# A change to a kernel

A Trainium2 kernel in raw Bass. Each change is traced through the code before it is run; then its result is given, and at the end why.

## The inputs

From the reference program:

~~~python
kernel_name = 'mk_macaron_d1_jaxref_r8_ca2da3'
_drawn_inputs = setup_inputs
def setup_inputs(seed: int=0):
    np.random.seed(seed)
    _w = jnp.asarray
    def _L0_attn_setup():
        import jax, jax.numpy as jnp
        import numpy as np
        HEADS = 16
        def _split_heads(t, h):
            b, y, hd = t.shape
            d = hd // h
            return t.reshape(b, y, h, d).transpose(0, 2, 1, 3).reshape(b * h, y, d)
        def _merge_heads(t, b, h):
            bh, y, d = t.shape
            return t.reshape(b, h, y, d).transpose(0, 2, 1, 3).reshape(b, y, h * d)
        key = jax.random.key(seed)
        ks = jax.random.split(key, 5)
        B, S, D = (8, 512, 128)
        scale = 1.0 / np.sqrt(D)
        x = jax.random.normal(ks[0], (B, S, D), dtype=jnp.float32)
        Wq = jax.random.normal(ks[1], (D, D), dtype=jnp.float32) * scale
        Wk = jax.random.normal(ks[2], (D, D), dtype=jnp.float32) * scale
        Wv = jax.random.normal(ks[3], (D, D), dtype=jnp.float32) * scale
        Wo = jax.random.normal(ks[4], (D, D), dtype=jnp.float32) * scale
        return {'x': x, 'Wq': Wq, 'Wk': Wk, 'Wv': Wv, 'Wo': Wo}
    _L0_attn_in = _L0_attn_setup()
    def _L0_ffn_setup():
        import jax, jax.numpy as jnp
        import numpy as np
        B, S, DIM = (4, 256, 128)
        E, K, HID = (8, 2, 512)
        key = jax.random.key(seed)
        ks = jax.random.split(key, 8)
        init = lambda k, sh: jax.random.normal(k, sh, jnp.float32) * 0.02
        return {'x': jax.random.normal(ks[0], (B, S, DIM), jnp.float32), 'gate_w': init(ks[1], (DIM, E)), 'gate_b': jnp.zeros((E,), jnp.float32), 'w1': init(ks[2], (E, DIM, HID)), 'b1': jnp.zeros((E, HID), jnp.float32), 'w2': init(ks[3], (E, HID, DIM)), 'b2': jnp.zeros((E, DIM), jnp.float32), 'ws1': init(ks[4], (DIM, HID)), 'bs1': jnp.zeros((HID,), jnp.float32), 'ws2': init(ks[5], (HID, DIM)), 'bs2': jnp.zeros((DIM,), jnp.float32)}
    _L0_ffn_in = _L0_ffn_setup()
    _d = {'L0_attn_x': _L0_attn_in['x'], 'L0_attn_Wq': _L0_attn_in['Wq'], 'L0_attn_Wk': _L0_attn_in['Wk'], 'L0_attn_Wv': _L0_attn_in['Wv'], 'L0_attn_Wo': _L0_attn_in['Wo'], 'L0_ffn_gate_w': _L0_ffn_in['gate_w'], 'L0_ffn_gate_b': _L0_ffn_in['gate_b'], 'L0_ffn_w1': _L0_ffn_in['w1'], 'L0_ffn_b1': _L0_ffn_in['b1'], 'L0_ffn_w2': _L0_ffn_in['w2'], 'L0_ffn_b2': _L0_ffn_in['b2'], 'L0_ffn_ws1': _L0_ffn_in['ws1'], 'L0_ffn_bs1': _L0_ffn_in['bs1'], 'L0_ffn_ws2': _L0_ffn_in['ws2'], 'L0_ffn_bs2': _L0_ffn_in['bs2']}
    _x0 = _d['L0_attn_x']
    _d['L0_attn_x'] = jax.random.normal(jax.random.fold_in(jax.random.key(seed), 1), (32, 256, 128), dtype=_x0.dtype)
    del _x0
    return _d
def setup_inputs(seed=0):
    import zlib
    import numpy as np
    out = dict(_drawn_inputs(seed))
    spreads = {'L0_ffn_gate_b': (0.0, 0.1),
     'L0_ffn_b1': (0.0, 0.416),
     'L0_ffn_b2': (0.0, 0.1),
     'L0_ffn_bs1': (0.0, 0.317),
     'L0_ffn_bs2': (0.0, 0.1)}
    factors = {}
    for name, (base, spread) in spreads.items():
        noise = np.random.default_rng([zlib.crc32(name.encode()), seed]).standard_normal(out[name].shape)
        drawn = base * np.exp(spread * noise) if base else spread * noise
        out[name] = jnp.asarray(drawn.astype(out[name].dtype))
    for name, factor in factors.items():
        out[name] = (out[name] * factor).astype(out[name].dtype)
    return out
~~~

## The kernel

This version passes the check below. Parts that the changes do not touch are left out, as marked.

~~~python
from contextlib import ExitStack
import numpy as np
import concourse.bass as bass
from concourse import mybir
F32 = mybir.dt.float32
BF16 = mybir.dt.bfloat16
I32 = mybir.dt.int32
ALU = mybir.AluOpType
ACT = mybir.ActivationFunctionType
AX = mybir.AxisListType
P = 128
HEAD = 8
EPS = 1e-5
BIG = 3.0e38
TILES = 8
HALF = TILES // 2
SEQS = TILES // 2
CHUNK = TILES * P
BT = 4
BLOCK = BT * P
STEPS = 8
RING = 4
AHEAD = 5
# ... lines 24 to 28 left out
def macaron_block(nc, x, wq, wk, wv, wo, gate_w, gate_b, w1, b1, w2, b2, ws1, bs1, ws2, bs2, out):
    batch, seq, dim = x.shape
    experts, _, hidden = w1.shape
    HC = hidden // P
    NX = experts + 1
# ... lines 34 to 37 left out
    per_group = chunks // groups
    gtok = tokens // groups
    SHARED = gtok // BLOCK
    ROUTED = (2 * gtok - experts) // BLOCK + experts
    NB = per_group * STEPS
    LATE = (0, 0, 0, 2)
    ROUTED_AT = [NB - ROUTED - late for late in LATE]
# ... lines 45 to 49 left out
    SROW = DUMMY + BLOCK
    NR = SROW + gtok
    NE = 4 * NB + 8
    K2 = 2 * TILES
    E_BASE = float(np.exp(1.0))
    EXP_BASE = float(np.exp(1.0 / np.sqrt(HEAD)))
    with ExitStack() as ctx:
# ... lines 57 to 113 left out
        first = sb("first", [P, TILES])
        oh = sb("oh", [P, 2, TILES, experts])
        assign = sb("assign", [P, TILES, experts], BF16)
        asum = sb("asum", [P, experts], BF16)
        arow = sb("arow", [P, experts])
# ... lines 119 to 134 left out
        gram = sb("gram", [P, SEQS, P])
# ... lines 136 to 168 left out
        c1 = psum("c1", [P, SEQS, P])
        xload = [sem(f"xload{i}") for i in range(per_group + 1)]
        wload = [sem(f"wload{i}") for i in range(2)]
        w_hi, w_lo = sem("w_hi"), sem("w_lo")
# ... lines 173 to 186 left out
        gate_done, assign_ready, rank_done = sem("gate_done"), sem("assign_ready"), sem("rank_done")
        dlog_ready, edl_ready, idx_ready = sem("dlog_ready"), sem("edl_ready"), sem("idx_ready")
        scattered, shared_stored = [[sem(f"{what}{i}") for i in range(2)] for what in ("scattered", "shared_stored")]
# ... lines 190 to 198 left out
        def norm_count(L, s, which):
            if L < 2:
                return s + L * per_group
# ... lines 202 to 212 stand in the diff
                return dict(tail, combine0=5, combine1=6, combine2=6, stats0=7, norm0=8, gram=8, ga=9, scores=10, turn0a=9,
                            turn0b=10, soft1=10, soft2=12, ct=13, weff=13, out=14, stats1=14, norm1=15, turn1=15, split=15,
# ... lines 215 to 221 stand in the diff
            at = plan(L, s)
            halves = [[] for _ in range(2 * STEPS)]
            for name, part in parts:
                if name in at:
# ... lines 226 to 238 stand in the diff
        def parity(L, s):
            return (s + 1) % 2 if L == 0 else 0
        def wait_apart(eng, sem, value):
            eng.wait_ge(sem, value)
            eng.sem_inc(passed, 1)
        def batch(s):
            return range(2 * s, 2 * s + 2)
        def look_up(eng, table, n, most):
            return nc.values_load(table[0:1, bass.ds(n, 1)], engines=[eng.engine], min_val=0, max_val=most,
                                  skip_runtime_bounds_check_because="the table is built from counts that bound its values")
        def first_buffer(L):
            return (L * per_group) - 2
        def buffer_free(eng, sems, per_stage, L, s):
            if L == 0:
                if s >= 2:
                    eng.wait_ge(sems[parity(L, s)], per_stage + (0 if parity(L, s) else 16))
            else:
                eng.wait_ge(sems[0], s * per_stage + (first_buffer(L) * per_stage + 16))
        block = ctx.enter_context(nc.Block())
        @block.sync
        def _(sp):
# ... lines 260 to 262 left out
            sp.sem_inc(shared_stored[0], 16)
            def load_x(c):
                sp.dma_start(X[:, c * TILES:(c + 1) * TILES, :].rearrange("p (b j) d -> p b j d", b=SEQS),
                             x_v[c]).then_inc(xload[min(c, per_group)], 16)
            def load_expert(n):
                e = SH if n == 0 else n - 1
                if n >= 2:
                    sp.wait_ge(w_lo, 2 * (n - 1))
                sp.dma_start(wst[:, n % 2, 0, :], ws1 if e == SH else w1[e]).then_inc(wload[n % 2], 16)
                sp.dma_start(wst[:, n % 2, 1, :].rearrange("p (j d) -> p j d", j=HC),
                             (ws2 if e == SH else w2[e]).rearrange("(j p) d -> p j d", p=P)).then_inc(wload[n % 2], 16)
            def store_shared(L, s):
                wait_apart(sp, split_lo, s + (L * per_group + 1))
                row = s * CHUNK + ((L * NR) + SROW)
                sp.dma_start(xbuf[bass.ds(row, CHUNK), :].rearrange("(p t) d -> p t d", t=TILES),
                             xhl[:, parity(L, s), :, :]).then_inc(shared_stored[parity(L, s)], 16)
# ... lines 279 to 290 left out
            def pad_slots(L):
                sp.wait_ge(table_ready, L + 1)
                for e in range(experts):
                    row = look_up(sp, padrow, e, 4 * NR - BLOCK)
                    sp.dma_start(xbuf[bass.ds(row, BLOCK), :].rearrange("(p j) d -> p j d", j=BT), zero[:, :, :])\
                        .then_inc(padded, 16)
                sp.wait_ge(padded, 16 * experts * (L + 1))
            def fetch_shared(L, s):
                row = s * CHUNK
                if isinstance(s, int) and row >= (SHARED - LATE[L - 2]) * BLOCK:
                    row += (NB - SHARED) * BLOCK
# ... lines 302 to 311 left out
            for c in range(per_group):
                load_x(c)
                if c == 0:
# ... lines 315 to 319 left out
                    sp.dma_start(b1row[experts * HC:NX * HC, :], bs1.rearrange("(j p) -> j p", p=P)).then_inc(aload, 16)
                    sp.dma_start(b2row[0:experts, :], b2).then_inc(aload, 16)
                    sp.dma_start(b2row[experts:NX, :], bs2.rearrange("(a d) -> a d", a=1)).then_inc(aload, 16)
            load_expert(0)
            load_expert(1)
            for c in range(per_group, chunks):
                load_x(c)
            sp.wait_ge(const_ready, 1)
# ... lines 328 to 334 stand in the diff
                        load_expert(n + 2)
                if s == 1:
                    for i in range(2):
                        sp.wait_ge(shared_stored[i], 16 + (0 if i else 16))
                    sp.wait_ge(const_ready, 2)
# ... lines 340 to 354 stand in the diff
                for u in range(STEPS):
                    n = s * STEPS + ((L - 1) * NB + u)
                    if L >= 2 and first and u == 1:
# ... lines 358 to 376 stand in the diff
                sp.wait_ge(y_stored[t], 16 * (NB // RING * 4 + 1))
            for s in range(per_group):
# ... lines 379 to 383 left out
            for t in range(RING):
                sp.wait_ge(block_in[t], 16 * (NB // RING * 4 + 1 + (t < AHEAD - RING)))
        @block.gpsimd
        def _(pool):
# ... lines 388 to 402 left out
            put(pool.memset(asum[:, :], 0.0))
            put(pool.memset(rtab[:, :], DUMMY))
            put(pool.iota(rev[:, :], [[-1, experts]], base=experts, channel_multiplier=0, allow_small_or_imprecise_dtypes=True))
            put(pool.iota(ecap[:, :], [[CAP, experts]], base=0, channel_multiplier=0, allow_small_or_imprecise_dtypes=True))
            put(pool.iota(nidx[:, :], [[1, RT]], base=0, channel_multiplier=0, allow_small_or_imprecise_dtypes=True))
            pool.wait_ge(pool_order, order[0])
            for g in range(4):
                early = SHARED - LATE[g]
                put(pool.iota(rtab[:, g * NB:g * NB + early], [[BLOCK, early]], base=g * NR + SROW, channel_multiplier=0))
                if LATE[g]:
                    put(pool.iota(rtab[:, (g + 1) * NB - LATE[g]:(g + 1) * NB], [[BLOCK, LATE[g]]],
                                  base=g * NR + SROW + early * BLOCK, channel_multiplier=0))
            for m in (idf, idb):
                put(pool.affine_select(out=m[:, :], in_=m[:, :], compare_op=ALU.not_equal, fill=1.0, base=0,
                                       pattern=[[-1, P]], channel_multiplier=1))
            put(pool.affine_select(out=upper[:, :], in_=upper[:, :], compare_op=ALU.is_ge, fill=1.0, base=0,
                                   pattern=[[-1, P]], channel_multiplier=1))
            put(pool.affine_select(out=tri[:, :, :], in_=tri[:, :, :], compare_op=ALU.is_ge, fill=0.0, base=0,
                                   pattern=[[1, experts], [-1, experts]], channel_multiplier=0))
            mk = mask[:, :].rearrange("p (k i) -> p k i", i=HEAD)
            put(pool.affine_select(out=mk, in_=mk, compare_op=ALU.is_ge, fill=0.0, base=0,
                                   pattern=[[-HEAD, P // HEAD], [0, HEAD]], channel_multiplier=1))
            pool.wait_ge(pool_order, order[0])
            pool.affine_select(out=mk, in_=mk, compare_op=ALU.is_ge, fill=0.0, base=HEAD - 1,
                               pattern=[[HEAD, P // HEAD], [0, HEAD]], channel_multiplier=-1).then_inc(const_ready, 1)
            pool.dma_start(xbuf[DUMMY:DUMMY + BLOCK, :].rearrange("(p j) d -> p j d", j=BT), zero[:, :, :]).then_inc(scattered[0], 16)
            pool.sem_inc(combined, FREE)
            def root(n):
                pool.wait_ge(var_ready, n + 1)
                pool.tensor_tensor(rstd[:, :], ve[:, :], mhalf[:, :], ALU.pow).then_inc(rstd_ready, 1)
            def gate_exp(r):
                pool.wait_ge(dlog_ready, r + 1)
                pool.tensor_tensor(edl[:, :], ebase[:, :], dlog[:, :], ALU.pow).then_inc(edl_ready, 1)
# ... lines 436 to 439 left out
            def scatter(r, par, rows=range(K2)):
                if rows[0] == 0:
                    pool.wait_ge(split_lo, r + 1)
                    wait_apart(pool, idx_ready, r + 1)
                for a in rows:
                    pool.indirect_dma_start(xbuf[:, :], bass.IndirectOffsetOnAxis(idx[:, par, a:a + 1], 0),
                                            xhl[:, par, a % TILES, :], None).then_inc(scattered[par], 16)
            def gather(L, s, par=0, rows=range(K2)):
# ... lines 448 to 453 left out
                    wait_apart(pool, gidx_ready, k + 1)
                for a in rows:
# ... lines 456 to 470 stand in the diff
                pool.wait_ge(table_ready, L - 1)
                for t in range(RING):
                    late = 1 if t >= RING - LATE[L - 2] else 0
                    pool.wait_ge(y_stored[t], 16 * (NB // RING * (L - 1) + 1 - late))
# ... lines 475 to 482 stand in the diff
                head_exp((L - 2) * per_group)
                gather(L, 1, 0, part(0, 1))
                root(norm_count(L, 0, 1))
                gather(L, 1, 0, part(1, 8))
# ... lines 487 to 497 stand in the diff
                    if not last:
                        gather(L, s + 1, 0, part(1, 8))
                with pool.Fori(1, per_group - 1) as s:
                    rest(s, False)
                rest(per_group - 1, True)
            scatter(4 * per_group - 1, 0)
            gate_exp(4 * per_group - 1)
            outputs_stored(4)
            with pool.Fori(0, per_group) as s:
# ... lines 507 to 510 left out
            pool.wait_ge(scattered[0], 16 + 16 * K2 * first_buffer(4))
        @block.tensor
        def _(pe):
# ... lines 514 to 517 left out
            pe.transpose(c0[:, 3, 0:NX * HC], b1row[:, :], idf[0:NX * HC, 0:NX * HC])
            pe.transpose(c0[:, 3, NX * HC:NX * HC + NX], b2row[:, :], idf[0:NX, 0:NX]).then_inc(wT_ready, 1)
            pe.wait_ge(wT_sb, 5)
            def turn_half(n, h, bank=None):
# ... lines 522 to 524 left out
                for t in range(HALF):
                    last = pe.transpose((bank or c0)[:, t, :], xn[:, h * HALF + t, :], idf[:, :])
                last.then_inc(xn_turned, 1)
            def turn_both(n):
                turn_half(n, 0)
                turn_half(n, 1, c1)
            def gate(n, r):
                pe.wait_ge(xnT_ready, n * 2 + 2)
                for t in range(TILES):
                    last = pe.matmul(c1[:, 0, t * experts:(t + 1) * experts], xnT[:, t * P:(t + 1) * P], gw[:, :],
                                     start=True, stop=True)
                last.then_inc(gate_done, 1)
            def rank(r):
                pe.wait_ge(assign_ready, r + 1)
# ... lines 539 to 541 left out
                for t in range(1, TILES):
                    last = pe.matmul(o[:, t:, :], onesb[:, :], assign[:, 0:TILES - t, :], start=False, stop=t == TILES - 1)
                last.then_inc(rank_done, 1)
            def count(L):
                pe.wait_ge(sums_ready, L + 1)
                pe.matmul(c1[:, 0, 0:experts], onesb[:, :], asum[:, :], start=True, stop=True).then_inc(count_done, 1)
            def att_gram(n, t):
                pe.wait_ge(xn_ready, n + 1)
                for b in range(SEQS):
                    for j in range(2):
                        v = xn[:, 2 * b + j, :]
                        last = pe.matmul(c1[:, b, :], v, v, start=j == 0, stop=j == 1)
                last.then_inc(gram_done, 1)
            def att_product(ready, t, lhsT, rhs, done):
                pe.wait_ge(ready, t + 1)
                for b in range(SEQS):
                    last = pe.matmul(c1[:, b, :], lhsT[:, b, :], rhs, start=True, stop=True)
                last.then_inc(done, 1)
            def att_out(n, t):
                pe.wait_ge(weff_sb, t + 1)
                pe.wait_ge(xnT_ready, n * 2 + 2)
                for h, bank in enumerate((c0, c1)):
                    for a in range(HALF):
                        tile = h * HALF + a
                        last = pe.matmul(bank[:, a, :], xnT[:, tile * P:(tile + 1) * P], weff[:, tile // 2, :],
                                         start=True, stop=True)
                    last.then_inc(att_done, 1)
            def turn_block(n, slot, landed):
                pe.wait_ge(block_in[slot], landed)
                pe.wait_ge(xT_ready, n + FREE)
                for h in range(2):
                    for j in range(BT):
                        last = pe.transpose(tps[:, h, j, :], xin[:, slot, j, h * P:(h + 1) * P], idb[:, :])
                last.then_inc(turned, 1)
# ... lines 576 to 587 left out
            def turn_y(n, u):
                pe.wait_ge(yT_ready, n + (1 + FREE))
                pe.wait_ge(y_ready, n + FREE)
                for t in range(BT):
                    last = pe.transpose(yps[:, t, :], yT[:, u % 2, t * P:(t + 1) * P], idf[:, :])
                last.then_inc(y_turned, 1)
            def down(n, u, e):
                g = u % 2
                pe.wait_ge(yT_ready, n + FREE)
                for j in range(HC):
# ... lines 598 to 603 left out
                    wl = w2l[:, bass.ds(e, 1), j * P:(j + 1) * P].rearrange("p a d -> p (a d)")
                    pe.matmul(ytps[:, :], wh, gh[:, g, j, :], start=j == 0, stop=False)
                    pe.matmul(ytps[:, :], wh, gl[:, g, j, :], start=False, stop=False)
# ... lines 607 to 636 stand in the diff
                    ("turn0a", lambda: turn_half(n0, 0)),
                    ("ga", lambda: att_product(gram_sb, t_, gram, wkT[:, :], a_done)),
# ... lines 639 to 643 left out
                    ("turn1", lambda: turn_both(n1)),
                    ("gate", lambda: gate(n1, s + L * per_group))])
# ... lines 646 to 653 stand in the diff
                    for piece in pieces[2 * u]:
                        piece()
# ... lines 656 to 659 left out
            for L in range(1, 5):
                iterations(pe, L, blocks_and_chunks)
        @block.scalar
        def _(act):
# ... lines 664 to 666 left out
            act.activation(b1t[:, :], c0[:, 3, 0:NX * HC], ACT.Copy).then_inc(wT_sb, 1)
            act.activation(b2t[:, :], c0[:, 3, NX * HC:NX * HC + NX], ACT.Copy).then_inc(wT_sb, 1)
            def weights_high(n):
                e = SH if n == 0 else n - 1
                act.wait_ge(wload[n % 2], 32 * (n // 2 + 1))
                act.activation(w1h[:, e, :], wst[:, n % 2, 0, :], ACT.Copy).then_inc(w_hi, 1)
                act.activation(w2h[:, e, :], wst[:, n % 2, 1, :], ACT.Copy).then_inc(w_hi, 1)
            def split_high(L, s):
                act.wait_ge(xn_ready, norm_count(L, s, 1) + 1)
                buffer_free(act, scattered, 16 * K2, L, s)
                buffer_free(act, shared_stored, 16, L, s)
                act.activation(xhl[:, parity(L, s), :, 0:P], xn[:, :, :], ACT.Copy).then_inc(split_hi, 1)
            def take_xnT(n, h, bank=None):
                act.wait_ge(xn_turned, n * 2 + (h + 2))
                act.activation(xnT[:, h * HALF * P:(h + 1) * HALF * P], (bank or c0)[:, :, :].rearrange("p t d -> p (t d)"), ACT.Copy)\
                    .then_inc(xnT_ready, 1)
            def take(done, t, dst, kept):
                act.wait_ge(done, t + 1)
                act.activation(dst[:, :, :], c1[:, :, :], ACT.Copy).then_inc(kept, 1)
# ... lines 686 to 705 left out
            def hidden_values(n):
                gelus(n, n, (0, 1), SH)
                high(n, n, 0)
                gelus(n, n, (2, 3), SH)
                high(n, n, 1)
            act.sem_inc(xn_turned, 1)
            act.sem_inc(gelu_done, FREE)
# ... lines 713 to 737 stand in the diff
                    ("turn0b", lambda: take_xnT(n0, 1)),
                    ("ct", lambda: take(ct_done, t_, cT, ct_sb)),
                    ("weff", lambda: take(weff_done, t_, weff, weff_sb)),
                    ("turn1", lambda: (take_xnT(n1, 0), take_xnT(n1, 1, c1))),
                    ("split", lambda: split_high(L, s))])
# ... lines 743 to 749 stand in the diff
                    high(n + 2, u + 2, 0)
                    gelus(n + 2, u + 2, (2, 3), e_next)
                    high(n + 2, u + 2, 1)
                    for piece in pieces[2 * u]:
                        piece()
                    take_y(n, u, s * (16 * STEPS // RING) + 16 * ((L - 1) * NB // RING + u // RING + 1))
                    take_yT(n + 1, u + 1, e_down)
                    for piece in pieces[2 * u + 1]:
                        piece()
            for L in range(1, 5):
                iterations(act, L, blocks_and_chunks)
        @block.vector
        def _(dve):
            class Order:
                base, n = 0, 0
            def step(inst):
                Order.n += 1
                inst.then_inc(dve_order, 1)
            def settle():
                dve.wait_ge(dve_order, Order.base + Order.n)
            def weights_low(n):
                e = SH if n == 0 else n - 1
                dve.wait_ge(w_hi, 2 * n + 2)
                dve.tensor_tensor(w1l[:, e, :], wst[:, n % 2, 0, :], w1h[:, e, :], ALU.subtract).then_inc(w_lo, 1)
                dve.tensor_tensor(w2l[:, e, :], wst[:, n % 2, 1, :], w2h[:, e, :], ALU.subtract).then_inc(w_lo, 1)
            def tile_of(c, t):
                return X[:, bass.ds(c * TILES + t, 1), :].rearrange("p a d -> p (a d)")
            def stats(c, n):
                for t in range(TILES):
                    step(dve.bn_stats(st6[:, t, :], tile_of(c, t)))
                wait_apart(dve, dve_order, Order.base + Order.n)
                for t in range(TILES):
                    step(dve.bn_aggr(mv[:, t, :], st6[:, t, :]))
                settle()
                dve.tensor_scalar(ve[:, :], mv[:, :, 1], EPS, None, ALU.add).then_inc(var_ready, 1)
            def normalise(c, n):
                dve.wait_ge(rstd_ready, n + 1)
                dve.wait_ge(xn_turned, n * 2 + 1)
                for t in range(TILES):
                    last = dve.tensor_scalar(xn[:, t, :], tile_of(c, t),
                                             mv[:, t, 0:1], rstd[:, t:t + 1], ALU.subtract, ALU.mult)
                last.then_inc(xn_ready, 1)
            def split_low(L, s):
                par = parity(L, s)
                dve.wait_ge(split_hi, s + (L * per_group + 1))
                dve.tensor_tensor(xhl[:, par, :, P:2 * P], xn[:, :, :], xhl[:, par, :, 0:P], ALU.subtract).then_inc(split_lo, 1)
# ... lines 796 to 799 left out
            def choose(k, src):
                step(dve.reduce_max(m12[:, k, :], src, AX.X))
                settle()
                step(dve.tensor_tensor(cand[:, :, :], src, over_e(m12[:, k, :]), ALU.is_ge))
                settle()
                step(dve.tensor_tensor(cand[:, :, :], cand[:, :, :], over_t(rev[:, :]), ALU.mult))
                settle()
                step(dve.reduce_max(first[:, :], cand[:, :, :], AX.X))
                settle()
                step(dve.tensor_tensor(oh[:, k, :, :], over_t(rev[:, :]), over_e(first[:, :]), ALU.is_equal))
                settle()
            def route(L, s):
                dve.wait_ge(gate_done, s + (L * per_group + 1))
                step(dve.tensor_tensor(lg[:, :, :], c1[:, 0, 0:TILES * experts].rearrange("p (t e) -> p t e", t=TILES),
                                       over_t(gb[:, :]), ALU.add))
                settle()
                choose(0, lg[:, :, :])
                step(dve.scalar_tensor_tensor(lg2[:, :, :], oh[:, 0, :, :], -BIG, lg[:, :, :], ALU.mult, ALU.add))
                settle()
# ... lines 819 to 836 stand in the diff
                settle()
                dve.tensor_scalar(idx[:, parity(L, s), :], here.rearrange("p a k -> p (a k)"), float(L * NR), None, ALU.add)\
                    .then_inc(idx_ready, 1)
            def weights(L, s):
                c = chunk_of(L, s)
                dve.wait_ge(edl_ready, s + (L * per_group + 1))
                step(dve.tensor_scalar(den[:, :], edl[:, :], 1.0, None, ALU.add))
                settle()
                step(dve.reciprocal(rden[:, :], den[:, :]))
                settle()
# ... lines 847 to 849 left out
            TAIL_STEPS = 12 + 5 + 4
            ROUTE_STEPS = 2 * TILES + TAIL_STEPS
            COMBINE_STEPS = 2 * TILES
            ATT_STEPS = 2 * TILES + 6 + 2
            def table(L):
                def bc(ap, n):
                    return ap.unsqueeze(1).to_broadcast([ap.shape[0], n, experts])
                routed = slice(L * NB + ROUTED_AT[L], L * NB + ROUTED_AT[L] + RT)
                dve.wait_ge(count_done, L + 1)
                step(dve.tensor_copy(cnt[:, :], c1[:, 0, 0:experts]))
                step(dve.memset(asum[:, :], 0.0))
                settle()
                step(dve.tensor_scalar(cnt_i[:, :], cnt[:, :], float(BLOCK - 1), None, ALU.add))
                step(dve.tensor_tensor(padf[:, :], cnt[0:1, :], ecap[0:1, :], ALU.add))
                settle()
                step(dve.tensor_scalar(padrow[:, :], padf[:, :], float(L * NR), None, ALU.add))
                step(dve.tensor_scalar(nb_i[:, :], cnt_i[:, :], BLOCK.bit_length() - 1, None, ALU.arith_shift_right))
                settle()
                step(dve.tensor_copy(nb[:, :], nb_i[:, :]))
                settle()
                step(dve.tensor_tensor(cumm[:, :, :], tri[:, :, :], bc(nb[0:1, :], experts), ALU.mult))
                settle()
                step(dve.reduce_sum(cum[:, :], cumm[:, :, :], AX.X))
                settle()
# ... lines 874 to 900 left out
                dve.tensor_tensor(gix[:, g * per_group:(g + 1) * per_group, :].rearrange("p c k -> p (c k)"), allpos, shift[:, :],
                                  ALU.add).then_inc(table_ready, 1)
            TABLE_STEPS = 24
            def note_sums():
                settle()
                dve.tensor_copy(arow[:, 0:1], asum[:, 0:1]).then_inc(sums_ready, 1)
            def combine_choice(L, s, ch, par=0, times=None):
                k = s + (L - 2) * per_group
                c = chunk_of(L, s)
                if ch == 0:
                    dve.wait_ge(gathered[par], (k + 1 if times is None else times) * (16 * K2))
# ... lines 912 to 917 left out
            def combine_shared(L, s):
# ... lines 919 to 922 left out
                dve.scalar_tensor_tensor(xa, ysh[:, :, :], 0.5, xa, ALU.mult, ALU.add).then_inc(combined, 1)
                wait_apart(dve, combined, k + (1 + FREE))
            def att_soft1(t):
                dve.wait_ge(scores_done, t + 1)
                step(dve.tensor_tensor(gm[:, :, :], c1[:, :, :], mask[:, :].unsqueeze(1).to_broadcast([P, SEQS, P]), ALU.mult))
                settle()
                step(dve.reduce_sum(hd[:, :, :], gm[:, :, :].rearrange("p b (k i) -> p b i k", i=HEAD), AX.X))
                settle()
                step(dve.reduce_max(hmx[:, :], hd[:, :, :], AX.X))
                settle()
                dve.tensor_tensor(hd2[:, :, :], hd[:, :, :], hmx[:, :].unsqueeze(2).to_broadcast([P, SEQS, HEAD]), ALU.subtract)\
                    .then_inc(hd_ready, 1)
            def att_soft2(t):
                dve.wait_ge(exp_ready, t + 1)
                step(dve.reduce_sum(hsum[:, :], hex_[:, :, :], AX.X))
                settle()
                step(dve.reciprocal(hrec[:, :], hsum[:, :]))
                settle()
                step(dve.tensor_tensor(hp[:, :, :], hex_[:, :, :], hrec[:, :].unsqueeze(2).to_broadcast([P, SEQS, HEAD]), ALU.mult))
                settle()
                for b in range(SEQS):
                    last = dve.tensor_tensor(prob[:, b, :].rearrange("p (k i) -> p k i", i=HEAD),
                                             mask[:, :].rearrange("p (k i) -> p k i", i=HEAD),
                                             hp[:, b, :].unsqueeze(1).to_broadcast([P, P // HEAD, HEAD]), ALU.mult)
                last.then_inc(prob_ready, 1)
            def att_add(L, s, t):
                c = chunk_of(L, s)
                for h, bank in enumerate((c0, c1)):
                    dve.wait_ge(att_done, t * 2 + (h + 1))
                    xa = X[:, bass.ds(c * TILES + h * HALF, HALF), :]
                    dve.tensor_tensor(xa, bank[:, :, :], xa, ALU.add).then_inc(att_added, 1)
                wait_apart(dve, att_added, t * 2 + 2)
            ATT_STEPS -= 2
# ... lines 956 to 964 left out
                dve.tensor_tensor(gl[:, g, 2:4, :], g32[:, g, 2:4, :], gh[:, g, 2:4, :], ALU.subtract).then_inc(lo_done, 1)
            dve.sem_inc(xT_ready, FREE)
# ... lines 967 to 978 stand in the diff
                    for n in batch(s):
                        weights_low(n)
# ... lines 981 to 1003 stand in the diff
                n0 = norm_count(L, s, 0)
                n1 = norm_count(L, s, 1)
                t_ = s + (L - 2) * per_group
# ... lines 1007 to 1013 stand in the diff
                    ("combine1", lambda: combine_choice(L, s, 1)),
                    ("combine2", lambda: combine_shared(L, s)),
                    ("stats0", lambda: stats(c, n0)),
                    ("count", note_sums),
                    ("table", lambda: table(L - 1)),
                    ("norm0", lambda: normalise(c, n0)),
                    ("soft1", lambda: att_soft1(t_)),
                    ("soft2", lambda: att_soft2(t_)),
                    ("out", lambda: att_add(L, s, t_)),
                    ("stats1", lambda: stats(c, n1)),
                    ("norm1", lambda: normalise(c, n1)),
                    ("split", lambda: split_low(L, s))])
                for u in range(STEPS):
                    n = s * STEPS + ((L - 1) * NB + u)
                    take_xT(n + 3, u + 3)
                    for piece in pieces[2 * u]:
                        piece()
                    split_block(n + 2, u + 2)
                    for piece in pieces[2 * u + 1]:
# ... lines 1033 to 1054 stand in the diff
                combine_choice(5, s, 1, s % 2)
                combine_shared(5, s)
                total += COMBINE_STEPS
# ... lines 1058 to 1075 left out
~~~

## The check

Each version is built for the chip and then run in the instruction-level simulator with its race detector on. The run must end, and the outputs must be finite and agree with the reference within bounds. A version can fail by a data race, a semaphore race, a deadlock, NaN or inf, wrong values, a read of memory that it has not written, or a refusal by the build. The simulator fills memory that was never written with NaN and refuses most reads of bytes that still belong to an earlier tile.

## Change 1, to the kernel above

~~~diff
--- before.py
+++ after.py
@@ -202,11 +202,13 @@
             return s * 2 + (2 * per_group + (L - 2) * 2 * per_group + which)
         def plan(L, s):
             first = isinstance(s, int)
+            if L == 1 and first:
+                return dict(last_norm=0, last_turn=1, last_split=1, last_gate=2, last_expert=8, route=3, rank=4, take_ranks=5, slots=5,
+                            weights=6, count=6, table=7, stats1=9, norm1=11, turn1=13, split=14, gate=15)
             if L == 1:
-                return dict(stats1=0, norm1=2, turn1=4, gate=6, route=7, rank=9, split=10, slots=11, weights=13)
+                return dict(route=0, rank=1, stats1=1, take_ranks=2, slots=2, norm1=3, weights=4, turn1=5, gate=7, split=10)
             if first:
-                tail = dict(route=0, rank=1, slots=2, weights=5) if L > 2 else {}
-                tail.update(count=3, table=4)
+                tail = dict(route=0, rank=1, take_ranks=2, slots=2, weights=5, count=3, table=4)
                 if L == 4:
                     tail.update(weights=10)
                     return dict(tail, combine0=11, combine1=12, combine2=13)
@@ -215,7 +217,7 @@
                             gate=15)
             if L == 4:
                 return dict(combine0=11, combine1=12, combine2=13)
-            return dict(route=0, rank=1, combine0=1, slots=2, combine1=2, combine2=3, stats0=3, weights=4, norm0=4, gram=5,
+            return dict(route=0, rank=1, combine0=1, take_ranks=2, slots=5, combine1=2, combine2=3, stats0=3, weights=6, norm0=4, gram=5,
                         ga=6, scores=7, turn0a=7, turn0b=8, soft1=7, soft2=9, ct=10, weff=11, out=12, stats1=12, norm1=13,
                         turn1=14, split=14, gate=15)
         def place(L, s, parts):
@@ -226,13 +228,10 @@
                     halves[at[name]].append(part)
             return halves
         def tail_of(L, s):
-            if L == 1:
-                return L, s
             return (L - 1, per_group - 1) if isinstance(s, int) else (L, s - 1)
         def iterations(eng, L, body):
-            if L > 1:
-                body(L, 0)
-            with eng.Fori(1 if L > 1 else 0, per_group) as s:
+            body(L, 0)
+            with eng.Fori(1, per_group) as s:
                 body(L, s)
         def chunk_of(L, s):
             return s + (L % groups) * per_group
@@ -328,7 +327,7 @@
             for g in range(1, 4):
                 sp.dma_start(xbuf[g * NR + DUMMY:g * NR + DUMMY + BLOCK, :].rearrange("(p j) d -> p j d", j=BT),
                              zero[:, :, :]).then_inc(zero_ready, 16)
-            for s in range(per_group):
+            for s in range(per_group - 1):
                 store_shared(0, s)
                 for n in batch(s):
                     if n + 2 < NX:
@@ -340,15 +339,13 @@
                     for n in range(RING):
                         load_block(n, n)
             sp.wait_ge(zero_ready, 48)
-            for i in range(2):
-                sp.wait_ge(shared_stored[i], 32 + (0 if i else 16))
             sp.wait_ge(scattered[0], 16)
-            sp.wait_ge(scattered[1], 2 * 16 * K2)
+            sp.wait_ge(shared_stored[1], 32)
             for n in range(RING, AHEAD):
                 load_block(n, n % RING)
             def blocks_and_chunks(L, s):
                 first = isinstance(s, int)
-                if L < 4:
+                if L < 4 and not (L == 1 and first):
                     wait_apart(sp, shared_stored[0], s * 16 + (16 * (first_buffer(L) + 1)))
                 if L >= 2 and not first:
                     fetch_shared(L, s)
@@ -358,19 +355,21 @@
                         for t in range(RING):
                             sp.wait_ge(y_stored[t], 16 * (NB // RING * (L - 1) + 1 + (t < u)))
                         fetch_shared(L, s)
+                    if L == 1 and first and n + AHEAD == (SHARED // per_group) * (per_group - 1):
+                        store_shared(0, per_group - 1)
+                        load_expert(NX - 1)
+                        sp.wait_ge(shared_stored[0], 32 + 16)
                     if u + AHEAD == ROUTED_AT[L - 1]:
-                        if L == 1:
-                            wait_apart(sp, scattered[0], s * (16 * K2) + (16 * K2 * first_buffer(L) + 16))
-                        elif first:
+                        if first:
                             pad_slots(L - 1)
                             sp.wait_ge(scattered[0], 16 * K2 * first_buffer(L) + 16)
+                            sp.wait_ge(scattered[1], 2 * 16 * K2)
                     load_block(n + AHEAD, (u + AHEAD) % RING)
                     store_block(L, s, u)
                 if L < 4:
                     store_shared(L, s)
                 else:
                     store_chunk(L, s)
-            pad_slots(0)
             for L in range(1, 5):
                 iterations(sp, L, blocks_and_chunks)
             for t in range(RING):
@@ -456,15 +455,17 @@
                     pool.indirect_dma_start(yg[:, par, a, :], None, ybuf[L % groups][:, :],
                                             bass.IndirectOffsetOnAxis(gidx[:, par, a:a + 1], 0)).then_inc(gathered[par], 16)
             root(norm_count(0, 0, 1))
-            for s in range(per_group):
+            for s in range(per_group - 1):
                 gate_exp(s)
-                if s < per_group - 1:
-                    root(norm_count(0, s + 1, 1))
-                    scatter(s, parity(0, s))
-            with pool.Fori(0, per_group) as s:
+                root(norm_count(0, s + 1, 1))
+                scatter(s, parity(0, s))
+            gate_exp(per_group - 1)
+            scatter(per_group - 1, 0)
+            root(norm_count(1, 0, 1))
+            with pool.Fori(1, per_group) as s:
+                gate_exp(s + (per_group - 1))
                 root(norm_count(1, s, 1))
                 scatter(s + (per_group - 1), 0)
-                gate_exp(s + per_group)
             def part(a, b):
                 return range(a * K2 // 8, b * K2 // 8)
             def outputs_stored(L):
@@ -475,8 +476,7 @@
             for L in range(2, 4):
                 outputs_stored(L)
                 gather(L, 0)
-                if L > 2:
-                    gate_exp(L * per_group - 1)
+                gate_exp(L * per_group - 1)
                 scatter(L * per_group - 1, 0, part(0, 3))
                 root(norm_count(L, 0, 0))
                 scatter(L * per_group - 1, 0, part(3, 8))
@@ -487,11 +487,10 @@
                 def rest(s, last):
                     r = s + (L * per_group - 1)
                     gate_exp(r)
-                    scatter(r, 0, part(0, 2))
                     root(norm_count(L, s, 0))
-                    scatter(r, 0, part(2, 5))
+                    scatter(r, 0, part(0, 4))
                     head_exp(s + (L - 2) * per_group)
-                    scatter(r, 0, part(5, 8))
+                    scatter(r, 0, part(4, 8))
                     if not last:
                         gather(L, s + 1, 0, part(0, 1))
                     root(norm_count(L, s, 1))
@@ -607,30 +606,31 @@
                     last = pe.matmul(ytps[:, :], wl, gh[:, g, j, :], start=False, stop=j == HC - 1)
                 last.then_inc(down_done, 1)
             pe.sem_inc(down_done, FREE)
-            for s in range(per_group):
+            for s in range(per_group - 1):
                 n1 = norm_count(0, s, 1)
                 turn_both(n1)
-                if s == per_group - 1:
+                if s == 2:
                     turn_block(2, 2, 16)
                     up(1, 1, SH)
                 gate(n1, s)
-                if s == per_group - 1:
+                if s == 2:
                     down(0, 0, SH)
                 rank(s)
-                if s == per_group - 2:
+                if s == 1:
                     pe.wait_ge(w_lo, 2)
                     turn_block(0, 0, 16)
                     turn_block(1, 1, 16)
                     up(0, 0, SH)
-            count(0)
-            pe.wait_ge(w_lo, 2 * NX)
             def blocks_and_chunks(L, s):
                 first = isinstance(s, int)
                 n0 = norm_count(L, s, 0)
                 n1 = norm_count(L, s, 1)
                 t_ = s + (L - 2) * per_group
                 Lt, st = tail_of(L, s)
+                n_last = norm_count(0, per_group - 1, 1)
                 pieces = place(L, s, [
+                    ("last_turn", lambda: turn_both(n_last)),
+                    ("last_gate", lambda: gate(n_last, per_group - 1)),
                     ("rank", lambda: rank(st + Lt * per_group)),
                     ("count", lambda: count(L - 1)),
                     ("gram", lambda: att_gram(n0, t_)),
@@ -646,8 +646,10 @@
                 e_next = look_up(pe, etab, s * STEPS + ((L - 1) * NB + 1), SH)
                 for u in range(STEPS):
                     n = s * STEPS + ((L - 1) * NB + u)
-                    if u == ROUTED_AT[L - 1] - 2 and (first or L == 1):
+                    if u == ROUTED_AT[L - 1] - 2 and first:
                         pe.wait_ge(table_ready, L)
+                        if L == 1:
+                            pe.wait_ge(w_lo, 2 * NX)
                     e_down, e_next = e_next, look_up(pe, etab, n + 2, SH)
                     turn_block(n + 3, (u + 3) % RING, s * (16 * STEPS // RING) + 16 * ((L - 1) * NB // RING + (u + 3) // RING + 1))
                     up(n + 2, u + 2, e_next)
@@ -713,25 +715,25 @@
             act.sem_inc(y_ready, FREE)
             act.sem_inc(yT_ready, FREE)
             act.sem_inc(y_turned, FREE)
-            for s in range(per_group):
+            for s in range(per_group - 1):
                 split_high(0, s)
                 take_xnT(norm_count(0, s, 1), 0)
                 take_xnT(norm_count(0, s, 1), 1, c1)
                 for n in batch(s):
                     weights_high(n)
-                if s == per_group - 1:
-                    hidden_values(1)
-                if s == per_group - 2:
-                    hidden_values(0)
-            for n in range(2 * per_group, NX):
-                weights_high(n)
+                if s >= 1:
+                    hidden_values(s - 1)
             take_yT(0, 0, SH)
             def blocks_and_chunks(L, s):
                 first = isinstance(s, int)
                 n0 = norm_count(L, s, 0)
                 n1 = norm_count(L, s, 1)
                 t_ = s + (L - 2) * per_group
+                n_last = norm_count(0, per_group - 1, 1)
                 pieces = place(L, s, [
+                    ("last_turn", lambda: (take_xnT(n_last, 0), take_xnT(n_last, 1, c1))),
+                    ("last_split", lambda: (split_high(0, per_group - 1), [weights_high(n) for n in batch(per_group - 1)])),
+                    ("last_expert", lambda: weights_high(NX - 1)),
                     ("gram", lambda: take(gram_done, t_, gram, gram_sb)),
                     ("turn0a", lambda: take_xnT(n0, 0)),
                     ("ga", lambda: take(a_done, t_, gA, a_sb)),
@@ -743,7 +745,7 @@
                 e_next = look_up(act, etab, s * STEPS + ((L - 1) * NB + 1), SH)
                 for u in range(STEPS):
                     n = s * STEPS + ((L - 1) * NB + u)
-                    if u == ROUTED_AT[L - 1] - 2 and (first or L == 1):
+                    if u == ROUTED_AT[L - 1] - 2 and first:
                         act.wait_ge(table_ready, L)
                     e_down, e_next = e_next, look_up(act, etab, n + 2, SH)
                     gelus(n + 2, u + 2, (0, 1), e_next)
@@ -819,18 +821,19 @@
                 choose(1, lg2[:, :, :])
                 dve.tensor_tensor(assign[:, :, :], oh[:, 0, :, :], oh[:, 1, :, :], ALU.add).then_inc(assign_ready, 1)
                 dve.tensor_tensor(dlog[:, :], m12[:, 1, :], m12[:, 0, :], ALU.subtract).then_inc(dlog_ready, 1)
-            def slots(L, s):
-                r = s + L * per_group
-                dve.wait_ge(rank_done, r + 1)
-                buffer_free(dve, scattered, 16 * K2, L, s)
+            def take_ranks(L, s):
+                dve.wait_ge(rank_done, s + (L * per_group + 1))
                 step(dve.tensor_tensor(rk[:, :, :], c1[:, 0, 0:TILES * experts].rearrange("p (t e) -> p t e", t=TILES),
                                        over_t(ecap[:, :]), ALU.add))
-                dve.wait_ge(assign_ready, r + 1)
+                dve.wait_ge(assign_ready, s + (L * per_group + 1))
                 step(dve.reduce_sum(arow[:, :], assign[:, :, :].rearrange("p t e -> p e t"), AX.X))
+                settle()
+                step(dve.tensor_tensor(asum[:, :], asum[:, :], arow[:, :], ALU.add))
+            def slots(L, s):
+                buffer_free(dve, scattered, 16 * K2, L, s)
                 settle()
                 step(dve.tensor_tensor(pick[:, :, :, :], oh[:, :, :, :],
                                        rk[:, :, :].unsqueeze(1).to_broadcast([P, 2, TILES, experts]), ALU.mult))
-                step(dve.tensor_tensor(asum[:, :], asum[:, :], arow[:, :], ALU.add))
                 settle()
                 here = pos[:, bass.ds(s, 1), :]
                 step(dve.reduce_sum(here.rearrange("p a (k t) -> p (a k) t", k=2), pick[:, :, :, :], AX.X))
@@ -967,12 +970,11 @@
             dve.wait_ge(const_ready, 2)
             dve.wait_ge(xload[0], 16)
             stats(0, norm_count(0, 0, 1))
-            for s in range(per_group):
-                last = s == per_group - 1
+            for s in range(per_group - 1):
                 n1 = norm_count(0, s, 1)
                 normalise(s, n1)
                 split_low(0, s)
-                if last:
+                if s == 2:
                     split_block(0, 0)
                     take_xT(2, 2)
                 if s > 0:
@@ -981,23 +983,19 @@
                 if s == 0:
                     dve.wait_ge(aload, 160)
                 route(0, s)
+                take_ranks(0, s)
                 slots(0, s)
-                if not last:
-                    dve.wait_ge(xload[s + 1], 16)
-                    stats(s + 1, n1 + 1)
+                dve.wait_ge(xload[s + 1], 16)
+                stats(s + 1, n1 + 1)
                 weights(0, s)
                 if s == 0:
                     for n in batch(s):
                         weights_low(n)
-                if s == per_group - 2:
+                if s == 1:
                     take_xT(0, 0)
                     take_xT(1, 1)
-            note_sums()
-            for n in range(2 * per_group, NX):
-                weights_low(n)
             split_block(1, 1)
-            table(0)
-            total = per_group * ROUTE_STEPS + TABLE_STEPS
+            total = (per_group - 1) * ROUTE_STEPS + 2 * TILES
             assert Order.n == total, (Order.n, total)
             dve.wait_ge(xload[per_group], 16 * per_group)
             def blocks_and_chunks(L, s):
@@ -1007,7 +1005,11 @@
                 c = chunk_of(L, s)
                 tail = tail_of(L, s)
                 pieces = place(L, s, [
+                    ("last_norm", lambda: normalise(per_group - 1, norm_count(0, per_group - 1, 1))),
+                    ("last_split", lambda: (split_low(0, per_group - 1), [weights_low(n) for n in batch(per_group - 1)])),
+                    ("last_expert", lambda: weights_low(NX - 1)),
                     ("route", lambda: route(*tail)),
+                    ("take_ranks", lambda: take_ranks(*tail)),
                     ("slots", lambda: slots(*tail)),
                     ("weights", lambda: weights(*tail)),
                     ("combine0", lambda: combine_choice(L, s, 0)),
@@ -1033,22 +1035,21 @@
                         piece()
             CHUNK_STEPS = {1: ROUTE_STEPS, 2: ROUTE_STEPS + COMBINE_STEPS + ATT_STEPS,
                            3: ROUTE_STEPS + COMBINE_STEPS + ATT_STEPS, 4: COMBINE_STEPS}
-            FIRST_STEPS = {2: ROUTE_STEPS - TAIL_STEPS + COMBINE_STEPS + ATT_STEPS + TABLE_STEPS,
+            FIRST_STEPS = {1: ROUTE_STEPS + TABLE_STEPS,
+                           2: ROUTE_STEPS + COMBINE_STEPS + ATT_STEPS + TABLE_STEPS,
                            3: ROUTE_STEPS + COMBINE_STEPS + ATT_STEPS + TABLE_STEPS,
                            4: TAIL_STEPS + COMBINE_STEPS + TABLE_STEPS}
             for L in range(1, 5):
                 per = CHUNK_STEPS[L]
-                if L > 1:
-                    Order.base, Order.n = total, 0
-                    blocks_and_chunks(L, 0)
-                    assert Order.n == FIRST_STEPS[L], (L, Order.n, FIRST_STEPS[L])
-                    total += FIRST_STEPS[L]
-                start = 1 if L > 1 else 0
-                with dve.Fori(start, per_group) as s:
-                    Order.base, Order.n = s * per + (total - start * per), 0
+                Order.base, Order.n = total, 0
+                blocks_and_chunks(L, 0)
+                assert Order.n == FIRST_STEPS[L], (L, Order.n, FIRST_STEPS[L])
+                total += FIRST_STEPS[L]
+                with dve.Fori(1, per_group) as s:
+                    Order.base, Order.n = s * per + (total - per), 0
                     blocks_and_chunks(L, s)
                     assert Order.n == per, (L, Order.n, per)
-                total += (per_group - start) * per
+                total += (per_group - 1) * per
             for s in range(per_group):
                 Order.base, Order.n = total, 0
                 combine_choice(5, s, 0, s % 2, 3 * per_group + s // 2 + 1 if s % 2 == 0 else s // 2 + 1)
~~~

### Trace

1. The diff, hunk by hunk.
   - `plan`: a new L=1 first-chunk plan, a new L=1 loop plan, and `take_ranks` added everywhere. In the L=2,3 loops `slots` moves to half 5 and `weights` to 6.
   - `tail_of` and `iterations`: L=1 gets a peeled s=0 whose tail is (0,3).
   - sp: the prologue covers three chunks. `store_shared(0,3)` and `load_expert(8)` move into the block loop. `pad_slots(0)` moves to `u + AHEAD == ROUTED_AT`. Semaphores include shared_stored, scattered, w_lo.
   - pool: reordered `gate_exp`, `root` and `scatter`.
   - pe, act: chunk 3's turn, gate and split, and the last experts' weights, become pieces. Buffers are c0, c1, xnT, xhl, wst.
   - dve: `slots` is split into `take_ranks` (rk, arow, asum) and the rest, and the step totals change.

2. Numbers. x is 32x256x128, and the constants are consistent with 8 chunks, groups=2, per_group=4. Then gtok=4096, SHARED=8, ROUTED=15+8=23, NB=32, ROUTED_AT=[9,9,9,7], NX=9. Parity at L=0 is 1,0,1,0 for s=0..3.

3. Are blocks loaded before their rows are stored? At s==1, sp waits `shared_stored` [0]≥32 and [1]≥16, so chunks 0 and 1 are stored and blocks 0-3 are safe. Then `sp.wait_ge(shared_stored[1], 32)` covers chunk 2, which is blocks 4 and 5. Blocks 6 and 7 are chunk 3. The new branch fires at n+5==6, so n=1, and waits for 48 = 16 initial + store(0,1) + store(0,3) before `load_block(6)`. Closed.

4. Routed block 9 is loaded at u=4. `pad_slots(0)` waits table_ready≥1. Then scattered[0]≥256*2+16=528 covers the dummy fill and scatters 1 and 3, and scattered[1]≥512 covers scatters 0 and 2. All four layer-0 scatters are complete. Closed.

5. Can sp's wait for the table at u=4 deadlock? `table` is half 7, in dve's u=3. By then dve has needed `take_xT(6)`, so block 6, which sp loads at u=1. That load needs split_lo≥4 and w_lo≥14. Both come from `last_split` in half 1 of u=0, where dve has needed only block 3. sp's `store_block` at u=0 needs y of block 0, which act takes before its `pieces[1]`. dve's u=4 needs block 7, loaded at sp's u=2. No cycle.

6. Expert staging. `load_expert(8)` waits `2 * (n - 1)`=14, the low parts of experts 0..6, so wst slot 0 is free. act's `weights_high(6)` waits wload[0]≥128, and expert 8 brings it to 160 only after w_lo≥14, so no foreign increment can meet the 128. `weights_high(8)` waits 160. Expert 7 is loaded in sp's s=2 after w_lo≥12, and dve's `weights_low(5)` is in its s=2. pe waits w_lo≥18 at u=7, where `up` first takes n+2=9, the first routed block; `last_expert` is half 8, in u=4. Closed.

7. Prologue shift. At s=1, pe turns blocks 0 and 1 and runs `up(0,0,SH)` after w_lo≥2 (dve, end of s=0). dve's `take_xT(0,0)` and `(1,1)` are also in s=1, and act runs `hidden_values(0)`. At s=2 come block 2, `up(1)`, `down(0)`, dve's `split_block(0,0)` and act's `hidden_values(1)`. dve does `take_xT(2,2)` before `route(0,2)`, and pe turns block 2 before `gate`. sp issues the block loads after w_lo≥8, reached in dve's s=1 before `route`. Closed.

8. Pool order for layer 0. After scatter(2,1) come gate_exp(3) (route, half 3), scatter(3,0) (idx_ready, half 5), then root(4) (var_ready from `stats1`, half 9). dve asks in the order edl at 6, rstd at 11. root(3) is in pool's s=2, before `last_norm` in half 0. In the L=1 loop, pool waits on route (0), stats1 (1), idx (2); dve needs rstd at 3 and edl at 4. In the L=2,3 loops `root` for norm0 now precedes `scatter(r, 0, part(0, 4))`. This is needed because slots (5) follows norm0 (4), which needs that root. `head_exp` serves soft1 at 7, after slots. Consistent.

9. c1 reuse. In the L=1 first body the order is turn 1, gate 2, route 3, rank 4, take_ranks 5, count 6, table 7, turn1 13. `last_turn` overwrites c1 only after xn_ready from `last_norm`, which dve issues after `take_ranks(0, 2)`, whose read is settled. `count` waits `sums_ready`, and `note_sums` settles first. The next turn follows norm1, after the table. In the L=2,3 loops rank's c1 is read at half 2 and `gram` writes at 5 behind norm0's xn_ready. The delayed `slots` reads rk, not c1, so moving it to 5 is harmless.

10. Does the split lose a settle? `take_ranks` settles between arow and the asum add. The add has no settle after it, but `slots` begins `settle()` before pick, and `note_sums` settles before pe reads asum. rk and oh are rewritten only by the next tail, after this `slots`. pos for layer 0 is read by `table(0)` before `slots(1,0)` rewrites it in the next iteration. asum is cleared in `table` after count_done.

11. Buffer release. `split_high(0,3)` and `slots(0,3)` wait scattered[0]≥256+16; scatter(3) cannot yet have been issued, because it waits for both results. For (1,0), first_buffer=2 gives 528 and shared_stored 48. For (1,3) from L=2's first body: 768+528=1296 = 16+5*256, scatters 1,3,4,5,6. For L=1, s=1, sp's wait_apart value is 64 = 16+3*16. All match.

12. Step counts. A tail is 12+5+4=21; the five are rk, arow, asum, pick, here. Prologue: 4 stats (64) + 3 tails (63) = 127 = 3*37+16. L=1 first: 16+21+24 = 37+24. L=2 first gains the tail, so `ROUTE_STEPS` without the subtraction is right. The Fori base, `s * per + (total - per)`, equals total at s=1. The asserts hold.

13. L=2 first body. Pool does `outputs_stored(2)` and `gather(2,0)` before gate_exp(7). These need L=1's y stores and the earlier table, not dve's weights at half 5. The producer of `gidx_ready` is left out. scattered[0] for sp is 6*256+16: scatters 1,3,4,5,6,7.

14. Build. Every new piece reuses existing operands and engines, with no new buffer. One more body per engine is unrolled; the register cost is not visible.

15. Weighing. No fault was found. The riskiest new access is the load of block 6 from chunk 3's shared rows inside the block loop, closed by `sp.wait_ge(shared_stored[0], 32 + 16)` before it. Next is sp's wait on the table at u=4, closed by the table standing at half 7 with blocks up to 8 already loaded. The remaining risk sits in the left-out lines. The forecast is a pass.

Verdict before the run: it passes the check (chance of passing: 82 in 100).

### Result

The version passed the check.

## Why change 1 passed

A near version deadlocked:

~~~text
DeadlockException: Deadlock detected!
simulate(): machine quiescent with 20 timeline(s) still parked — deadlock:
  core 0 I-11561: parked on SemWait { wait: SyncWait { sync_type: semaphore, id: 105, ant_name: Some("wload0"), wait_mode: sem_ge_imm, wait_value: Some(160), wait_reg: None }, receive_overhead_ns: 8 }
  core 0 I-15862: parked on SemWait { wait: SyncWait { sync_type: semaphore, id: 107, ant_name: Some("w_hi"), wait_mode: sem_ge_imm, wait_value: Some(18), wait_reg: None }, receive_overhead_ns: 7 }
[cut]
~~~

From that version to this one:

~~~diff
--- before.py
+++ after.py
@@ -204,5 +204,5 @@
             first = isinstance(s, int)
             if L == 1 and first:
-                return dict(last_norm=0, last_turn=1, last_split=1, last_gate=2, route=3, rank=4, take_ranks=5, slots=5,
+                return dict(last_norm=0, last_turn=1, last_split=1, last_gate=2, last_expert=8, route=3, rank=4, take_ranks=5, slots=5,
                             weights=6, count=6, table=7, stats1=9, norm1=11, turn1=13, split=14, gate=15)
             if L == 1:
@@ -242,5 +242,5 @@
             eng.sem_inc(passed, 1)
         def batch(s):
-            return range(2 * s, 2 * s + 2 if s < per_group - 1 else NX)
+            return range(2 * s, 2 * s + 2)
         def look_up(eng, table, n, most):
             return nc.values_load(table[0:1, bass.ds(n, 1)], engines=[eng.engine], min_val=0, max_val=most,
@@ -358,4 +358,5 @@
                     if L == 1 and first and n + AHEAD == (SHARED // per_group) * (per_group - 1):
                         store_shared(0, per_group - 1)
+                        load_expert(NX - 1)
                         sp.wait_ge(shared_stored[0], 32 + 16)
                     if u + AHEAD == ROUTED_AT[L - 1]:
@@ -733,4 +734,5 @@
                     ("last_turn", lambda: (take_xnT(n_last, 0), take_xnT(n_last, 1, c1))),
                     ("last_split", lambda: (split_high(0, per_group - 1), [weights_high(n) for n in batch(per_group - 1)])),
+                    ("last_expert", lambda: weights_high(NX - 1)),
                     ("gram", lambda: take(gram_done, t_, gram, gram_sb)),
                     ("turn0a", lambda: take_xnT(n0, 0)),
@@ -1006,4 +1008,5 @@
                     ("last_norm", lambda: normalise(per_group - 1, norm_count(0, per_group - 1, 1))),
                     ("last_split", lambda: (split_low(0, per_group - 1), [weights_low(n) for n in batch(per_group - 1)])),
+                    ("last_expert", lambda: weights_low(NX - 1)),
                     ("route", lambda: route(*tail)),
                     ("take_ranks", lambda: take_ranks(*tail)),
~~~

The peeled last prologue trip was also the one that loaded expert 8: sp's loop is now `range(per_group - 1)`, whose last batch (4, 5) loads only experts 6 and 7.

In the near version no printed line loads expert 8, yet `batch(3)` ran to `NX`, so `last_split` included `weights_high(8)`. It waits for wload0 at 32·(8//2+1) = 160, while experts 0, 2, 4 and 6 bring only 128. That is the first parked wait. `weights_low(8)` waits for w_hi at 2·8+2 = 18, which only `weights_high(8)` completes: the second. The message names semaphores and values; the engines follow from the code.

Here `load_expert(NX - 1)` stands at n = 1, when n + 5 = 6. It waits for w_lo ≥ 14, reached by `weights_low(6)` in half 1, which needs nothing from expert 8. The conversions stand in half 8 (u = 4), before pe waits for `2 * NX` = 18 at u = 7. Whether the load alone, with the conversion left in half 1, would also run is not run.

The deciding rule comes from the code: a wait needs an issued increment. In the original kernel, sp's fourth prologue trip loaded expert 8.

On a chip. No chip run of this version is shown, and a pass in the simulator leaves that open.

The trace in hindsight. The forecast was right. Step 6 decided it: it follows `load_expert(8)` from w_lo ≥ 14 through wload 160 to pe's 18. Step 5 adds that sp reaches the load at u = 1 without a cycle. Step 13 left `gidx_ready` open and step 14 the register cost. `groups` = 2 in step 2 rests on left-out lines. The pass settles for the simulator and the build that these doubts cause no failure in the check.

To carry over. When the last trip of a prologue loop is peeled into later pieces, list every load that trip issued ahead for others, and check that each waiting consumer still has a load whose own wait does not depend on that consumer.
